# A change to a kernel

A Trainium2 kernel in Tile for eight cores. Each change is traced through the code before it is run; then its result is given, and at the end why.

## The inputs

From the reference program:

~~~python
kernel_name = 'mk_adaln_d1_jaxref_r8_0d9c51'
~~~

The reference program's inputs, by name, type and shape, before any split over the cores:

~~~text
L0_attn_x: bfloat16 [2, 1024, 256]
L0_attn_Wq: bfloat16 [256, 256]
L0_attn_bq: bfloat16 [256]
L0_attn_Wk: bfloat16 [256, 256]
L0_attn_bk: bfloat16 [256]
L0_attn_Wv: bfloat16 [256, 256]
L0_attn_bv: bfloat16 [256]
L0_attn_Wo: bfloat16 [256, 256]
L0_attn_bo: bfloat16 [256]
L0_ffn_gate_w: bfloat16 [32, 256]
L0_ffn_w1: bfloat16 [32, 256, 176]
L0_ffn_w2: bfloat16 [32, 176, 256]
L0_ffn_w3: bfloat16 [32, 256, 176]
L0_ffn_sw1: bfloat16 [256, 352]
L0_ffn_sw2: bfloat16 [352, 256]
L0_ffn_sw3: bfloat16 [256, 352]
L0_c: bfloat16 [2, 256]
L0_wmod: bfloat16 [256, 1536]
~~~

## The kernel

This version passes the check below. Parts that the changes do not touch are left out, as marked.

~~~python
import numpy as np
import concourse.bass as bass
import concourse.tile as tile
from concourse import mybir
import ml_dtypes
BF = mybir.dt.bfloat16
F32 = mybir.dt.float32
ACTF = mybir.ActivationFunctionType
ALU = mybir.AluOpType
AX = mybir.AxisListType
GROUPS = [list(range(8))]
NE = 32
NI = 176
# ... lines 14 to 24 left out
def _tables():
    bf = ml_dtypes.bfloat16
    ratio = np.float32(2.0 ** (-8.0 / 16))
    slopes = (ratio ** np.arange(1, 17, dtype=np.float32)).astype(np.float32)
    dist = np.arange(1 - 1024, 1, dtype=np.float32)
    auxr = np.zeros((8, 7, 1024), np.float32)
    for g in range(8):
        auxr[g, 0] = 1.0
        for h in range(2):
            v = (np.float32(4.0) * slopes[2 * g + h] * dist).astype(np.float32)
            hi = v.astype(bf).astype(np.float32)
            r = v - hi
            mid = r.astype(bf).astype(np.float32)
            lo = r - mid
            auxr[g, 1 + 3 * h] = hi
            auxr[g, 2 + 3 * h] = mid
            auxr[g, 3 + 3 * h] = lo
    auxl = np.zeros((7, 128), np.float32)
    for h in range(2):
        q0, k0 = 32 * h, 64 + 32 * h
        auxl[0, q0 + 16:q0 + 19] = 1.0
        auxl[0, k0 + 19:k0 + 22] = 1.0
        auxl[1 + 3 * h, q0 + 19] = -1.0
        for i in range(3):
            auxl[1 + 3 * h + i, k0 + 16 + i] = 1.0
    cw = np.zeros((8, 2, 16), np.float32)
    for p in range(8):
        cw[p, 0, 0:8] = np.arange(8) < p
        cw[p, 1, 0:8] = 1.0
        cw[p, 1, 8:16] = np.arange(8) < p
    ident = np.eye(128, dtype=np.float32)
    neg = -30000.0
    mkk = np.tril(np.full((128, 128), neg, np.float32), -1)
    tri = np.triu(np.ones((128, 128), np.float32), 1)
    ones = np.ones((128, 128), np.float32)
    sel = np.zeros((128, 128), np.float32)
# ... lines 61 to 63 left out
    mats = np.stack([ident, mkk, ones, tri, sel, mkk.T], axis=1)
    cw = np.ascontiguousarray(np.broadcast_to(cw[:, None], (8, 128, 2, 16)))
    return auxr.astype(bf), auxl.astype(bf), cw, mats.astype(bf)
def kernel(tc, ins, outs):
# ... lines 68 to 72 left out
    auxl_d = nc.inline_tensor(auxl_np, name="auxltab")
    cw_d = nc.inline_tensor(cw_np, name="cwtab")
    negi_d = nc.inline_tensor(np.ascontiguousarray(np.broadcast_to(-np.arange(1, 33, dtype=np.float32), (128, 32))), name="negitab")
    mats_d = nc.inline_tensor(mats_np, name="matstab")
    from contextlib import ExitStack
    with ExitStack() as st:
        sb = st.enter_context(tc.sbuf_pool(name="sb", bufs=1))
# ... lines 80 to 88 stand in the diff
                inc = cc.remote_dma_broadcast_einops(dst, src, remote_sem=r, **kw)
                cc.wait_inc(r, inc, acquire=[dst])
        pid = nc.sync.partition_id()
        xo = sb.tile([128, 2, 256], BF, name="xo")
        nc.sync.dma_start(out=xo[:], in_=x[:, bass.ds(pid * 128, 128), :].rearrange("b p d -> p b d"))
        c2 = sb.tile([2, 256], BF, name="c2")
        nc.scalar.dma_start(out=c2[:], in_=ins["L0_c"][:, :])
        mats = sb.tile([128, 6, 128], BF, name="mats")
        nc.scalar.dma_start(out=mats[:], in_=mats_d[:, :, :])
        ident, mkk, ones, tri, sel, mkq = [mats[:, i, :] for i in range(6)]
        wmod = sb.tile([128, 2, 1536], BF, name="wmod")
        wmsrc = ins["L0_wmod"].rearrange("(j p) m -> p j m", p=128)
        nc.scalar.dma_start(out=wmod[:, :, 0:512], in_=wmsrc[:, :, 0:512])
        auxr = sb.tile([7, 1024], BF, name="auxr")
        nc.sync.dma_start(out=auxr[:], in_=auxr_d[bass.ds(pid, 1), :, :].rearrange("g p t -> p (g t)"))
        auxl = sb.tile([7, 128], BF, name="auxl")
        nc.scalar.dma_start(out=auxl[:], in_=auxl_d[:, :])
        brow = sb.tile([1, 2, 32], BF, name="brow")
        wqkv = sb.tile([128, 3, 2, 32], BF, name="wqkv")
        for i, n in enumerate(["Wq", "Wk", "Wv"]):
# ... lines 109 to 115 stand in the diff
        nc.sync.dma_start(out=bvc[:], in_=ins["L0_attn_bv"].rearrange("(j p) -> p j", p=128))
        bor = sb.tile([1, 256], BF, name="bor")
        nc.sync.dma_start(out=bor[:], in_=ins["L0_attn_bo"].rearrange("(o m) -> o m", o=1))
        gw = sb.tile([32, 256], BF, name="gw")
        nc.sync.dma_start(out=gw[:], in_=ins["L0_ffn_gate_w"][:, :])
        cwt = sb.tile([128, 2, 16], F32, name="cwt")
# ... lines 122 to 125 left out
        w2s = sb.tile([128, 47, 256], BF, name="w2s")
        sw13 = sb.tile([128, 2, 2, 352], BF, name="sw13")
        w2flat = ins["L0_ffn_w2"].rearrange("e i d -> (e i) d")
        def load_w13(e0):
            return [nc.sync.dma_start(
                out=w13[:, wi, e0:e0 + 8, :],
                in_=ins["L0_ffn_" + n][e0:e0 + 8].rearrange("e (p j) i -> p e (j i)", j=2))
                for wi, n in enumerate(["w1", "w3"])]
        def load_w2(c0):
            return [nc.sync.dma_start(out=w2s[:, c0:c0 + 11, :],
                                      in_=w2flat[c0 * 128:(c0 + 11) * 128, :].rearrange("(c p) d -> p c d", p=128))]
        for wi, n in enumerate(["sw1", "sw3"]):
            nc.sync.dma_start(out=sw13[:, wi], in_=ins["L0_ffn_" + n].rearrange("(p j) i -> p j i", j=2))
        nc.sync.dma_start(out=w2s[:, 44:46, :], in_=ins["L0_ffn_sw2"][0:256, :].rearrange("(c p) d -> p c d", p=128))
        nc.sync.dma_start(out=w2s[0:96, 46, :], in_=ins["L0_ffn_sw2"][256:352, :])
        mrk = sb.tile([1, 4], BF, name="mrk")
        def gated(slot, src, loads):
            m = nc.gpsimd.tensor_copy(out=mrk[:, slot:slot + 1], in_=src)
# ... lines 144 to 166 stand in the diff
        scT = sb.tile([128, 2, 2], BF, name="scT")
        nc.vector.tensor_copy(out=scT[:], in_=ptp[:, 0:8].rearrange("p (j k) -> p j k", j=2)[:, :, 0:2])
        pm1 = sm("pm1")
# ... lines 170 to 207 stand in the diff
                in_=wqkv[:, i].rearrange("p j (h r) -> p j h r", h=2))
# ... lines 209 to 289 stand in the diff
            for h in range(2):
                for qi in range(8):
                    sp = big("sp")
                    n = (qi + 1) * 128
                    for c0 in range(0, n, 512):
                        w = min(512, n - c0)
                        nc.tensor.matmul(sp[:, c0:c0 + w], lhsT=qT[b][:, qi * 128:(qi + 1) * 128], rhs=kT[b][:, h, c0:c0 + w], start=True, stop=True)
                    nc.vector.tensor_tensor(out=sp[:, n - 128:n], in0=sp[:, n - 128:n], in1=mkq, op=ALU.add)
                    mf = wk.tile([128, 1], F32, name="mf")
                    nc.vector.tensor_reduce(out=mf[:], in_=sp[:, 0:n], axis=AX.X, op=ALU.max)
                    c = 32 * h + 20
                    nc.vector.tensor_copy(out=mcol[:, qi, c:c + 1], in_=mf[:])
                    nc.vector.tensor_tensor(out=mcol[:, qi, c + 1:c + 2], in0=mf[:], in1=mcol[:, qi, c:c + 1], op=ALU.subtract)
            for hf in range(2):
                pmx = sm("pmx")
                for t in range(4):
                    nc.tensor.matmul(pmx[:, t * 128:(t + 1) * 128], lhsT=mcol[:, 4 * hf + t, :], rhs=ident, start=True, stop=True)
                hs = slice(hf * 512, hf * 512 + 512)
                nc.vector.tensor_tensor(out=qT[b][:, hs], in0=qT[b][:, hs], in1=pmx[:], op=ALU.subtract)
            pcs = [sm("pcs") for _ in range(2)]
            for h in range(2):
                for ki in range(8):
                    sp = big("sp")
                    k0 = ki * 128
                    for c0 in range(k0 // 512 * 512, 1024, 512):
                        c1 = max(c0, k0)
                        nc.tensor.matmul(sp[:, c1:c0 + 512], lhsT=kT[b][:, h, k0:k0 + 128], rhs=qT[b][:, c1:c0 + 512], start=True, stop=True)
                    nc.vector.tensor_tensor(out=sp[:, k0:k0 + 128], in0=sp[:, k0:k0 + 128], in1=mkk, op=ALU.add)
                    p = wk.tile([128, 1024], BF, name="pTs", tag="pT%d" % (ki % 2), bufs=1)
                    nc.scalar.activation(p[:, k0:1024], sp[:, k0:1024], ACTF.Exp, scale=0.25)
                    for c0 in range(k0 // 512 * 512, 1024, 512):
                        c1 = max(c0, k0)
                        nc.tensor.matmul(pcs[c0 // 512][32 * h:32 * h + 17, c1 - c0:512], lhsT=vau[b][:, ki, h, :], rhs=p[:, c1:c0 + 512], start=ki == 0, stop=ki == 4 * (c0 // 512) + 3)
            cx = wk.tile([64, 1024], BF, name="cx", bufs=1)
            for h in range(2):
                for c in range(2):
                    nc.vector.tensor_copy(out=cx[32 * h:32 * h + 17, c * 512:c * 512 + 512], in_=pcs[c][32 * h:32 * h + 17, :])
            pcx = sm("pcx", BF)
            pcxv = pcx[:].rearrange("p (t r) -> p t r", t=8)
            for t in range(8):
                for h in range(2):
                    hs = slice(32 * h, 32 * h + 17)
                    nc.tensor.transpose(pcxv[:, t, 32 * h:32 * h + 17], cx[hs, t * 128:(t + 1) * 128], ident[hs, hs])
            for h in range(2):
                rlf = wk.tile([128, 8], F32, name="rl")
                nc.vector.reciprocal(out=rlf[:], in_=pcxv[:, :, 32 * h + 16])
# ... lines 336 to 418 stand in the diff
            mk = sb.tile([128, 32], BF, name="mk%d" % b)
            m8 = sb.tile([128, 8], F32, name="m8%d" % b)
# ... lines 421 to 458 stand in the diff
                    for j in range(2):
                        if gi == 16:
                            rhs = sw13[:, wi, j, :]
                        else:
                            rhs = w13[:, wi, 2 * gi:2 * gi + 2, j * NI:(j + 1) * NI]
# ... lines 464 to 469 stand in the diff
                    for k in range(2):
                        e = 2 * gi + k
                        nc.vector.scalar_tensor_tensor(out=hw[:, e * NI:(e + 1) * NI], in0=hh[:, 512 + k * NI:512 + (k + 1) * NI],
                                                       scalar=wg[b][:, e:e + 1], in1=s[:, k * NI:(k + 1) * NI], op0=ALU.mult, op1=ALU.mult)
            def tr(chunks):
                ptm = sm("ptm", BF)
# ... lines 476 to 515 stand in the diff
            nc.vector.tensor_tensor(out=ob[:], in0=yo[:], in1=x1[:, b, :], op=ALU.add)
            coll(every[:, b], ob[:], repeat="R p f -> S p R f")
# ... lines 518 to 527 stand in the diff
~~~

## The check

Each version is built for the chip and then run in the instruction-level simulator with its race detector on. The run must end, and the outputs must be finite and agree with the reference within bounds. A version can fail by a data race, a semaphore race, a deadlock, NaN or inf, wrong values, a read of memory that it has not written, or a refusal by the build. The simulator fills memory that was never written with NaN and refuses most reads of bytes that still belong to an earlier tile. Tile gives a tile its slot at its first write; tiles of one tag take their slots in the order in which the code first writes them, while other ready work may be reordered; a deadlock over slots is found when the kernel is built.

## Change 1, to the kernel above

~~~diff
--- before.py
+++ after.py
@@ -80,9 +80,9 @@
         wk = st.enter_context(tc.sbuf_pool(name="wk", bufs=2))
         ps = st.enter_context(tc.psum_pool(name="ps", bufs=1))
         def big(name):
-            return ps.tile([128, 1024], F32, name=name, tag="big", bufs=2)
+            return ps.tile([128, 1024], F32, name=name, tag="big", bufs=3)
         def sm(name, dt=F32):
-            return ps.tile([128, 512 if dt == F32 else 1024], dt, name=name, tag="sm", bufs=4)
+            return ps.tile([128, 512 if dt == F32 else 1024], dt, name=name, tag="sm", bufs=2)
         def coll(dst, src, **kw):
             with tc.collective(replica_groups=GROUPS, shared_outs=[dst], sems=1) as cc:
                 (r,) = cc.sems
@@ -109,7 +109,8 @@
             nc.sync.dma_start(out=wqkv[:, i], in_=ins["L0_attn_" + n].rearrange("(j p) m -> p j m", p=128))
         for i, n in enumerate(["bq", "bk"]):
             nc.sync.dma_start(out=brow[:, i, :], in_=ins["L0_attn_" + n].rearrange("(o m) -> o m", o=1))
-        nc.scalar.dma_start(out=wmod[:, :, 512:1536], in_=wmsrc[:, :, 512:1536])
+        def wload2():
+            nc.scalar.dma_start(out=wmod[:, :, 512:1536], in_=wmsrc[:, :, 512:1536])
         wo = sb.tile([128, 2, 256], BF, name="wo")
         nc.sync.dma_start(out=wo[:], in_=ins["L0_attn_Wo"].rearrange("(j p) m -> p j m", p=128))
         bvc = sb.tile([128, 2], BF, name="bvc")
@@ -144,23 +145,68 @@
             for fn, i in loads:
                 for d in fn(i):
                     tc.add_manual_dep(d.ins, m.ins.name, mybir.DependencyInfo(mybir.DependencyClass.Sync, mybir.DependencyReason.DATA), reason="weights behind the exchange")
+        done = {}
+        heap = []
+        def start(t, gen):
+            heap.append([t, len(heap), gen])
+        def run():
+            waiting = []
+            now = 0.0
+            while heap or waiting:
+                assert heap, [w[0] for w in waiting]
+                heap.sort(key=lambda e: (e[0], e[1]))
+                t, i, gen = heap.pop(0)
+                now = max(now, t)
+                try:
+                    r = next(gen)
+                except StopIteration:
+                    r = None
+                if isinstance(r, str):
+                    if r in done:
+                        heap.append([now, i, gen])
+                    else:
+                        waiting.append((r, i, gen))
+                elif r is not None:
+                    heap.append([now + r, i, gen])
+                for w in [w for w in waiting if w[0] in done]:
+                    waiting.remove(w)
+                    heap.append([now, w[1], w[2]])
+        def half(name, dt=F32):
+            t = big(name)
+            return t[:, 0:512] if dt == F32 else t[:].bitcast(dt)[:, 0:1024]
+        junk = sb.tile([1, 8], F32, name="junk")
+        nc.vector.memset(junk[:], 0.0)
+        nc.scalar.activation(junk[:], junk[:], ACTF.Tanh)
+        wqp = sb.tile([128, 2, 128], BF, name="wqp")
+        nc.vector.memset(wqp[:], 0.0)
         mhalf = sb.tile([128, 8], F32, name="mhalf")
         nc.vector.memset(mhalf[:], -0.5)
-        wqp = sb.tile([128, 2, 128], BF, name="wqp")
-        nc.vector.memset(wqp[:], 0.0)
+        euler = sb.tile([128, 32], F32, name="euler")
+        nc.vector.memset(euler[:], float(np.e))
         vau, kz = [], []
         for b in range(2):
-            z = sb.tile([128, 2, 1024], BF, name="kz%d" % b)
-            nc.gpsimd.memset(z[:], 0.0)
-            kz.append(z)
             v = sb.tile([128, 8, 2, 17], BF, name="vau%d" % b)
-            nc.gpsimd.memset(v[:], 1.0)
+            nc.vector.memset(v[:], 1.0)
             vau.append(v)
+            kz.append(sb.tile([128, 2, 1024], BF, name="kz%d" % b))
+        nc.gpsimd.memset(kz[0][:], 0.0)
+        wload2()
         th = sb.tile([2, 256], F32, name="th")
         nc.scalar.activation(th[:], c2[:], ACTF.Tanh, scale=0.5)
         sc = sb.tile([2, 256], BF, name="sc")
         nc.vector.scalar_tensor_tensor(out=th[:], in0=th[:], scalar=1.0, in1=c2[:], op0=ALU.add, op1=ALU.mult)
         nc.vector.tensor_scalar_mul(out=sc[:], in0=th[:], scalar1=0.5)
+        def rstd(dst, var):
+            nc.vector.tensor_scalar_add(out=dst, in0=var, scalar1=1e-5)
+            nc.gpsimd.tensor_tensor(out=dst, in0=dst, in1=mhalf[:, 0:dst.shape[1]], op=ALU.pow)
+        stt = sb.tile([128, 2, 6], F32, name="stt")
+        mv = sb.tile([128, 2, 2], F32, name="mv")
+        rs = sb.tile([128, 2], F32, name="rs")
+        for b in range(2):
+            nc.vector.bn_stats(out=stt[:, b, :], in_=xo[:, b, :])
+        for b in range(2):
+            nc.vector.bn_aggr(out=mv[:, b, :], in_=stt[:, b, :])
+        rstd(rs[:], mv[:, :, 1])
         ptp = sm("ptp", BF)
         for j in range(2):
             nc.tensor.transpose(ptp[:, 4 * j:4 * j + 2], sc[:, j * 128:(j + 1) * 128], ident[0:2, 0:2])
@@ -170,38 +216,33 @@
         for k in range(4):
             for j in range(2):
                 nc.tensor.matmul(pm1[:, 2 * k:2 * k + 2], lhsT=wmod[:, j, k * 128:(k + 1) * 128], rhs=scT[:, j, :], start=j == 0, stop=j == 1)
+        xn = sb.tile([128, 2, 256], BF, name="xn")
+        for b in range(2):
+            nc.vector.tensor_scalar(out=xn[:, b, :], in0=xo[:, b, :], scalar1=mv[:, b, 0:1], scalar2=rs[:, b:b + 1], op0=ALU.subtract, op1=ALU.mult)
         sac = sb.tile([128, 2, 2], F32, name="sac")
         cac = sb.tile([128, 2, 2], F32, name="cac")
         pm1v = pm1[:, 0:8].rearrange("p (k j r) -> p k j r", k=2, j=2)
         nc.vector.tensor_copy(out=sac[:], in_=pm1v[:, 0])
         nc.vector.tensor_scalar_add(out=cac[:], in0=pm1v[:, 1], scalar1=1.0)
-        def layernorm(src, dst, nt, tag):
-            stt = sb.tile([128, nt, 6], F32, name="stt" + tag)
-            mv = sb.tile([128, nt, 2], F32, name="mv" + tag)
-            rs = sb.tile([128, nt], F32, name="rs" + tag)
-            for t in range(nt):
-                nc.vector.bn_stats(out=stt[:, t, :], in_=src(t))
-                nc.vector.bn_aggr(out=mv[:, t, :], in_=stt[:, t, :])
-            nc.vector.tensor_scalar_add(out=rs[:], in0=mv[:, :, 1], scalar1=1e-5)
-            nc.gpsimd.tensor_tensor(out=rs[:], in0=rs[:], in1=mhalf[:, 0:nt], op=ALU.pow)
-            for t in range(nt):
-                nc.vector.tensor_scalar(out=dst(t), in0=src(t), scalar1=mv[:, t, 0:1], scalar2=rs[:, t:t + 1], op0=ALU.subtract, op1=ALU.mult)
         hTall = []
         for b in range(2):
-            xn = sb.tile([128, 256], BF, name="xn%d" % b)
-            layernorm(lambda t: xo[:, b, :], lambda t: xn[:], 1, "a%d" % b)
-            pt = sm("pt", BF)
+            pt = half("pt", BF)
             hTo = sb.tile([128, 2, 128], BF, name="hTo%d" % b)
             for j in range(2):
-                nc.tensor.transpose(pt[:, j * 128:(j + 1) * 128], xn[:, j * 128:(j + 1) * 128], ident)
-            nc.vector.tensor_scalar(out=hTo[:, 0, :], in0=pt[:, 0:128], scalar1=cac[:, 0, b:b + 1], scalar2=sac[:, 0, b:b + 1], op0=ALU.mult, op1=ALU.add)
-            nc.scalar.activation(hTo[:, 1, :], pt[:, 128:256], ACTF.Identity, scale=cac[:, 1, b:b + 1], bias=sac[:, 1, b:b + 1])
+                nc.tensor.transpose(pt[:, j * 128:(j + 1) * 128], xn[:, b, j * 128:(j + 1) * 128], ident)
+            for j in range(2):
+                if (j + b) % 2 == 0:
+                    nc.vector.tensor_scalar(out=hTo[:, j, :], in0=pt[:, j * 128:(j + 1) * 128], scalar1=cac[:, j, b:b + 1], scalar2=sac[:, j, b:b + 1], op0=ALU.mult, op1=ALU.add)
+                else:
+                    nc.scalar.activation(hTo[:, j, :], pt[:, j * 128:(j + 1) * 128], ACTF.Identity, scale=cac[:, j, b:b + 1], bias=sac[:, j, b:b + 1])
             ha = sb.tile([128, 8, 256], BF, name="hTall%d" % b)
+            hTall.append((ha, hTo))
+        def gather_h(b):
+            ha, hTo = hTall[b]
             coll(ha[:], hTo[:].rearrange("p j t -> p (j t)"), repeat="R p f -> S p R f")
-            hTall.append(ha)
-        pw = ps.tile([128, 512], F32, name="pw", tag="sm", bufs=4)
-        for i in range(14):
-            nc.tensor.matmul(pw[:], lhsT=ident, rhs=mats[:, 0:4, :], start=True, stop=True)
+        gather_h(0)
+        nc.gpsimd.memset(kz[1][:], 0.0)
+        gather_h(1)
         for i in range(2):
             nc.vector.tensor_copy(
                 out=wqp[:, :, 64 * i:64 * i + 64].rearrange("p j (h r) -> p j h r", h=2)[:, :, :, 0:16],
@@ -209,81 +250,96 @@
             nc.vector.tensor_copy(
                 out=auxl[0:1, 64 * i:64 * i + 64].rearrange("p (h r) -> p h r", h=2)[:, :, 0:16],
                 in_=brow[:, i, :].rearrange("p (h r) -> p h r", h=2))
-        gated(0, hTall[1][0:1, 0, 0:1], [(load_w13, 0), (load_w13, 8)])
-        qT, kT = [], []
+        pw = big("pw")
+        for i in range(8):
+            nc.tensor.matmul(pw[:, 0:512], lhsT=ident, rhs=mats[:, 0:4, :], start=True, stop=True)
+        scB = sb.tile([128, 2, 2, 128], BF, name="scB")
+        gab = sb.tile([128, 2, 2, 256], F32, name="gab")
+        sbc = sb.tile([128, 2, 2], F32, name="sbc")
+        cbc = sb.tile([128, 2, 2], F32, name="cbc")
+        gT = sb.tile([128, 2, 32], BF, name="gT")
+        bop = sb.tile([1, 256], BF, name="bop")
+        gs = sb.tile([128, 2, 256], F32, name="gs")
+        g2 = sb.tile([128, 2, 256], F32, name="g2")
+        for j in range(2):
+            nc.vector.tensor_copy(out=scB[:, j], in_=scT[:, j, :].unsqueeze(2).to_broadcast([128, 2, 128]))
+        def gains(gi, off):
+            pg = half("pg")
+            for b in range(2):
+                for j in range(2):
+                    nc.tensor.matmul(pg[:, b * 256:(b + 1) * 256], lhsT=scB[:, j, b], rhs=wmod[:, j, off:off + 256], start=j == 0, stop=j == 1)
+            pgv = pg.rearrange("p (b d) -> p b d", b=2)
+            nc.vector.tensor_scalar_mul(out=g2[:], in0=pgv, scalar1=2.0)
+            nc.vector.tensor_scalar(out=gs[:], in0=g2[:], scalar1=0.0, scalar2=-0.5, op0=ALU.is_ge, op1=ALU.add)
+            nc.vector.scalar_tensor_tensor(out=g2[:], in0=g2[:], scalar=-1.0, in1=g2[:], op0=ALU.mult, op1=ALU.max)
+            nc.vector.scalar_tensor_tensor(out=gab[:, gi], in0=g2[:], scalar=0.5, in1=gs[:], op0=ALU.max, op1=ALU.mult)
+        def mod2():
+            gains(0, 512)
+            yield 1.5
+            pm2 = half("pm2")
+            for k, off in enumerate([768, 1024]):
+                for jd in range(2):
+                    for j in range(2):
+                        nc.tensor.matmul(pm2[:, (2 * k + jd) * 2:(2 * k + jd) * 2 + 2],
+                                         lhsT=wmod[:, j, off:off + 256].rearrange("p (q j) -> p j q", j=2)[:, jd, :],
+                                         rhs=scT[:, j, :], start=j == 0, stop=j == 1)
+            pm2v = pm2[:, 0:8].rearrange("p (k j r) -> p k j r", k=2, j=2)
+            nc.vector.tensor_copy(out=sbc[:], in_=pm2v[:, 0])
+            nc.vector.tensor_scalar_add(out=cbc[:], in0=pm2v[:, 1], scalar1=1.0)
+            pgt = half("pgt", BF)
+            for j in range(2):
+                nc.tensor.transpose(pgt[:, j * 32:(j + 1) * 32], gw[:, :].rearrange("e (q j) -> e j q", j=2)[:, j, :], ident[0:32, 0:32])
+            nc.vector.tensor_copy(out=gT[:], in_=pgt[:, 0:64].rearrange("p (j e) -> p j e", j=2))
+            pbo = half("pbo")
+            for j in range(2):
+                nc.tensor.matmul(pbo[0:1, 0:256], lhsT=bvc[:, j:j + 1], rhs=wo[:, j, :], start=j == 0, stop=False)
+            nc.tensor.matmul(pbo[0:1, 0:256], lhsT=ones[0:1, 0:1], rhs=bor[:, :], start=False, stop=True)
+            nc.vector.tensor_copy(out=bop[:], in_=pbo[0:1, 0:256])
+            yield 1.0
+        def mod3():
+            gains(1, 1280)
+            yield 1.0
+        ENG = [mybir.EngineType.PE, mybir.EngineType.Activation, mybir.EngineType.DVE]
+        qT = [sb.tile([128, 1024], BF, name="qk%d" % b) for b in range(2)]
+        kT = kz
         sq = [sb.tile([128, 1024], BF, name="sq%d" % b) for b in range(2)]
-        for b in range(2):
-            q = sb.tile([128, 1024], BF, name="qk%d" % b)
-            k = kz[b]
+        oks = [sb.tile([1, 1], mybir.dt.int32, name="ok%d" % b) for b in range(2)]
+        def qkv(b):
+            ha = hTall[b][0]
             for hf in range(2):
                 cs = slice(hf * 512, hf * 512 + 512)
-                pqk = sm("pqk")
-                nc.tensor.matmul(pqk[:], lhsT=auxl[:, :], rhs=auxr[:, cs], start=True, stop=False)
+                pqk = half("pqk")
+                nc.tensor.matmul(pqk, lhsT=auxl[:, :], rhs=auxr[:, cs], start=True, stop=False)
                 for j in range(2):
-                    nc.tensor.matmul(pqk[:].rearrange("p (r t) -> p r t", r=4), lhsT=wqp[:, j, :],
-                                     rhs=hTall[b][:, 4 * hf:4 * hf + 4, j * 128:(j + 1) * 128], start=False, stop=j == 1)
-                nc.vector.tensor_copy(out=q[:, cs], in_=pqk[:])
-                nc.scalar.activation(sq[b][:, cs], pqk[:], ACTF.Square)
-                nc.scalar.copy(k[0:32, 0, cs], pqk[64:96, :])
-                nc.vector.tensor_copy(out=k[32:64, 1, cs], in_=pqk[96:128, :])
-            pv = sm("pv")
+                    nc.tensor.matmul(pqk.rearrange("p (r t) -> p r t", r=4), lhsT=wqp[:, j, :],
+                                     rhs=ha[:, 4 * hf:4 * hf + 4, j * 128:(j + 1) * 128], start=False, stop=j == 1)
+                nc.vector.tensor_copy(out=qT[b][:, cs], in_=pqk)
+                nc.scalar.copy(kT[b][0:32, 0, cs], pqk[64:96, :])
+                nc.vector.tensor_copy(out=kT[b][32:64, 1, cs], in_=pqk[96:128, :])
+                yield 0.7
+            pv = half("pv")
             for t in range(8):
                 for j in range(2):
-                    nc.tensor.matmul(pv[:, t * 32:(t + 1) * 32], lhsT=hTall[b][:, t, j * 128:(j + 1) * 128], rhs=wqkv[:, 2, j], start=j == 0, stop=j == 1)
+                    nc.tensor.matmul(pv[:, t * 32:(t + 1) * 32], lhsT=ha[:, t, j * 128:(j + 1) * 128], rhs=wqkv[:, 2, j], start=j == 0, stop=j == 1)
             nc.vector.tensor_copy(out=vau[b][:, :, :, 0:16], in_=pv[:, 0:256].rearrange("p (t h r) -> p t h r", t=8, h=2))
-            qT.append(q)
-            kT.append(k)
-        ENG = [mybir.EngineType.PE, mybir.EngineType.Activation, mybir.EngineType.DVE]
+            done["qkv%d" % b] = 1
         def scores_ok(b):
-            pn = sm("pn")
+            yield "qkv%d" % b
+            nc.vector.tensor_tensor(out=sq[b][:], in0=qT[b][:], in1=qT[b][:], op=ALU.mult)
+            yield 0.8
+            pn = half("pn")
             for t in range(8):
                 nc.tensor.matmul(pn[:, t * 4:t * 4 + 4], lhsT=sq[b][:, t * 128:(t + 1) * 128], rhs=sel[:, 0:4], start=True, stop=True)
             mx = sb.tile([128, 2], BF, name="mx%d" % b)
             nc.vector.tensor_reduce(out=mx[:], in_=pn[:, 0:32].rearrange("p (t w h) -> p w t h", w=2, h=2), axis=AX.XY, op=ALU.max)
+            yield 0.8
             for w in range(2):
                 nc.tensor.matmul(pn[0:1, 128 + w * 128:256 + w * 128], lhsT=mx[:, w:w + 1], rhs=ident, start=True, stop=True)
             m1 = sb.tile([1, 2], F32, name="m1%d" % b)
             nc.vector.tensor_reduce(out=m1[:], in_=pn[0:1, 128:384].rearrange("p (w t) -> p w t", w=2), axis=AX.X, op=ALU.max)
-            ok = sb.tile([1, 1], mybir.dt.int32, name="ok%d" % b)
             nc.vector.scalar_tensor_tensor(out=m1[:, 0:1], in0=m1[:, 0:1], scalar=1.0, in1=m1[:, 1:2], op0=ALU.mult, op1=ALU.mult)
-            nc.vector.tensor_scalar(out=ok[:], in0=m1[:, 0:1], scalar1=57600.0, scalar2=None, op0=ALU.is_le)
-            return ok
-        def attend(b, q, ctx):
-            pT = {}
-            pctx, pcv = {}, {}
-            for h in range(2):
-                pctx[h] = sm("pctx")
-                pcv[h] = pctx[h][:, 0:136].rearrange("p (t r) -> p t r", t=8)
-            combos = [[(0, 0)], [(0, 1), (0, 7)], [(0, 2), (0, 6)], [(0, 3), (0, 5)], [(0, 4), (1, 4)],
-                      [(1, 0)], [(1, 1), (1, 7)], [(1, 2), (1, 6)], [(1, 3), (1, 5)]]
-            for ci, combo in enumerate(combos):
-                sp = big("sp")
-                p = wk.tile([128, 1024], BF, name="pT%d" % ci, tag="pT%d" % ci, bufs=1)
-                off = 0
-                for h, ki in combo:
-                    n = 1024 - ki * 128
-                    pT[(h, ki)] = p[:, off:off + n]
-                    c0 = 0
-                    while c0 < n:
-                        w = min(n - c0, 512 - (off + c0) % 512)
-                        first = c0 == 0
-                        nc.tensor.matmul(sp[:, off + c0:off + c0 + w], lhsT=kT[b][:, h, ki * 128:(ki + 1) * 128],
-                                         rhs=q[:, ki * 128 + c0:ki * 128 + c0 + w], start=True, stop=not first)
-                        if first:
-                            nc.tensor.matmul(sp[:, off:off + 128], lhsT=ident, rhs=mkk, start=False, stop=True)
-                        c0 += w
-                    off += n
-                nc.scalar.activation(p[:, 0:off], sp[:, 0:off], ACTF.Exp, scale=0.25)
-                if ci in (4, 8):
-                    h = 0 if ci == 4 else 1
-                    for qi in range(8):
-                        for kk in range(qi + 1):
-                            nc.tensor.matmul(pcv[h][:, qi, :], lhsT=pT[(h, kk)][:, (qi - kk) * 128:(qi - kk + 1) * 128],
-                                             rhs=vau[b][:, kk, h, :], start=kk == 0, stop=kk == qi)
-                    rl = wk.tile([128, 8], F32, name="rl")
-                    nc.vector.reciprocal(out=rl[:], in_=pcv[h][:, :, 16])
-                    nc.vector.tensor_tensor(out=ctx[:, :, 16 * h:16 * h + 16], in0=pcv[h][:, :, 0:16],
-                                            in1=rl[:].unsqueeze(2).to_broadcast([128, 8, 16]), op=ALU.mult)
+            nc.vector.tensor_scalar(out=oks[b][:], in0=m1[:, 0:1], scalar1=57600.0, scalar2=None, op0=ALU.is_le)
+            done["ok%d" % b] = 1
         def attend_true_max(b, ctx):
             mcol = wk.tile([128, 8, 128], BF, name="mcol", bufs=1)
             nc.vector.memset(mcol[:], 0.0)
@@ -336,83 +392,107 @@
                 nc.vector.tensor_tensor(out=ctx[:, :, 16 * h:16 * h + 16], in0=pcxv[:, :, 32 * h:32 * h + 16],
                                         in1=rlf[:].unsqueeze(2).to_broadcast([128, 8, 16]), op=ALU.mult)
         ctxs = [sb.tile([128, 8, 32], BF, name="ctx%d" % b) for b in range(2)]
-        def attention(b):
-            with tc.high_priority():
-                ok = scores_ok(b)
-            attend(b, qT[b], ctxs[b])
-            okr = nc.values_load(ok[0:1, 0:1], engines=ENG)
+        COMBOS = [[(0, 0)], [(0, 1), (0, 7)], [(0, 2), (0, 6)], [(0, 3), (0, 5)], [(0, 4), (1, 4)],
+                  [(1, 0)], [(1, 1), (1, 7)], [(1, 2), (1, 6)], [(1, 3), (1, 5)]]
+        def attend(b):
+            q, ctx = qT[b], ctxs[b]
+            yield "qkv%d" % b
+            if b:
+                yield "exp0"
+            pT = {}
+            pctx = sm("pctx")
+            pcv = [pctx[:, 136 * h:136 * h + 136].rearrange("p (t r) -> p t r", t=8) for h in range(2)]
+            def scores(ci):
+                sp = big("sp")
+                off = 0
+                for h, ki in COMBOS[ci]:
+                    n = 1024 - ki * 128
+                    c0 = 0
+                    while c0 < n:
+                        w = min(n - c0, 512 - (off + c0) % 512)
+                        first = c0 == 0
+                        nc.tensor.matmul(sp[:, off + c0:off + c0 + w], lhsT=kT[b][:, h, ki * 128:(ki + 1) * 128],
+                                         rhs=q[:, ki * 128 + c0:ki * 128 + c0 + w], start=True, stop=not first)
+                        if first:
+                            nc.tensor.matmul(sp[:, off:off + 128], lhsT=ident, rhs=mkk, start=False, stop=True)
+                        c0 += w
+                    off += n
+                p = wk.tile([128, 1024], BF, name="pT%d" % ci, tag="pT%d" % ci, bufs=1)
+                nc.scalar.activation(p[:, 0:off], sp[:, 0:off], ACTF.Exp, scale=0.25)
+                off = 0
+                for h, ki in COMBOS[ci]:
+                    pT[(h, ki)] = p[:, off:off + 1024 - ki * 128]
+                    off += 1024 - ki * 128
+            def values(h, q0, q1):
+                for qi in range(q0, q1):
+                    for kk in range(qi + 1):
+                        nc.tensor.matmul(pcv[h][:, qi, :], lhsT=pT[(h, kk)][:, (qi - kk) * 128:(qi - kk + 1) * 128],
+                                         rhs=vau[b][:, kk, h, :], start=kk == 0, stop=kk == qi)
+                if q1 == 8:
+                    rl = wk.tile([128, 8], F32, name="rl")
+                    nc.vector.reciprocal(out=rl[:], in_=pcv[h][:, :, 16])
+                    nc.vector.tensor_tensor(out=ctx[:, :, 16 * h:16 * h + 16], in0=pcv[h][:, :, 0:16],
+                                            in1=rl[:].unsqueeze(2).to_broadcast([128, 8, 16]), op=ALU.mult)
+            for ci in range(9):
+                scores(ci)
+                yield 0.95
+                if ci == 6:
+                    values(0, 0, 5)
+                elif ci == 7:
+                    values(0, 5, 8)
+            done["exp%d" % b] = 1
+            yield 0.5 if b else 1.2
+            values(1, 0, 5)
+            yield 0.3
+            values(1, 5, 8)
+            yield "ok%d" % b
+            yield 0.3
+            okr = nc.values_load(oks[b][0:1, 0:1], engines=ENG)
             with tc.If(okr < 1):
                 attend_true_max(b, ctxs[b])
-        scB = sb.tile([128, 2, 2, 128], BF, name="scB")
-        gab = sb.tile([128, 2, 2, 256], F32, name="gab")
-        sbc = sb.tile([128, 2, 2], F32, name="sbc")
-        cbc = sb.tile([128, 2, 2], F32, name="cbc")
-        gT = sb.tile([128, 2, 32], BF, name="gT")
-        bop = sb.tile([1, 256], BF, name="bop")
-        def mod2():
-            for j in range(2):
-                nc.vector.tensor_copy(out=scB[:, j], in_=scT[:, j, :].unsqueeze(2).to_broadcast([128, 2, 128]))
-            gs = sb.tile([128, 2, 256], F32, name="gs")
-            g2 = sb.tile([128, 2, 256], F32, name="g2")
-            for gi, off in enumerate([512, 1280]):
-                pg = sm("pg")
-                for b in range(2):
-                    for j in range(2):
-                        nc.tensor.matmul(pg[:, b * 256:(b + 1) * 256], lhsT=scB[:, j, b], rhs=wmod[:, j, off:off + 256], start=j == 0, stop=j == 1)
-                pgv = pg[:].rearrange("p (b d) -> p b d", b=2)
-                nc.vector.tensor_scalar_mul(out=g2[:], in0=pgv, scalar1=2.0)
-                nc.vector.tensor_scalar(out=gs[:], in0=g2[:], scalar1=0.0, scalar2=-0.5, op0=ALU.is_ge, op1=ALU.add)
-                nc.vector.scalar_tensor_tensor(out=g2[:], in0=g2[:], scalar=-1.0, in1=g2[:], op0=ALU.mult, op1=ALU.max)
-                nc.vector.scalar_tensor_tensor(out=gab[:, gi], in0=g2[:], scalar=0.5, in1=gs[:], op0=ALU.max, op1=ALU.mult)
-            pm2 = sm("pm2")
-            for k, off in enumerate([768, 1024]):
-                for jd in range(2):
-                    for j in range(2):
-                        nc.tensor.matmul(pm2[:, (2 * k + jd) * 2:(2 * k + jd) * 2 + 2],
-                                         lhsT=wmod[:, j, off:off + 256].rearrange("p (q j) -> p j q", j=2)[:, jd, :],
-                                         rhs=scT[:, j, :], start=j == 0, stop=j == 1)
-            pm2v = pm2[:, 0:8].rearrange("p (k j r) -> p k j r", k=2, j=2)
-            nc.vector.tensor_copy(out=sbc[:], in_=pm2v[:, 0])
-            nc.vector.tensor_scalar_add(out=cbc[:], in0=pm2v[:, 1], scalar1=1.0)
-            pgt = sm("pgt", BF)
-            for j in range(2):
-                nc.tensor.transpose(pgt[:, j * 32:(j + 1) * 32], gw[:, :].rearrange("e (q j) -> e j q", j=2)[:, j, :], ident[0:32, 0:32])
-            nc.vector.tensor_copy(out=gT[:], in_=pgt[:, 0:64].rearrange("p (j e) -> p j e", j=2))
-            pbo = sm("pbo")
-            for j in range(2):
-                nc.tensor.matmul(pbo[0:1, 0:256], lhsT=bvc[:, j:j + 1], rhs=wo[:, j, :], start=j == 0, stop=False)
-            nc.tensor.matmul(pbo[0:1, 0:256], lhsT=ones[0:1, 0:1], rhs=bor[:, :], start=False, stop=True)
-            nc.vector.tensor_copy(out=bop[:], in_=pbo[0:1, 0:256])
+            done["ctx%d" % b] = 1
         x1 = sb.tile([128, 2, 256], F32, name="x1")
         h2T = [sb.tile([128, 2, 128], BF, name="h2T%d" % b) for b in range(2)]
         wg = [sb.tile([128, 32], F32, name="wg%d" % b) for b in range(2)]
         cna = [sb.tile([128, 8, 32], BF, name="cna%d" % b) for b in range(2)]
         def mid(b):
+            yield "ctx%d" % b
             cr = sb.tile([128, 8, 32], BF, name="cr%d" % b)
             coll(cr[:], ctxs[b][:], rearrange="R p S f -> S p R f")
             if b == 0:
                 gated(1, cr[0:1, 0, 0:1], [(load_w2, 0), (load_w2, 11), (load_w13, 16)])
+            yield 2.0
             cT = sb.tile([128, 256], BF, name="cT%d" % b)
-            pct = sm("pct", BF)
+            pct = half("pct", BF)
             for j in range(2):
                 nc.tensor.transpose(pct[:, j * 128:(j + 1) * 128], cr[:, 4 * j:4 * j + 4, :].rearrange("p r f -> p (r f)"), ident)
             nc.vector.tensor_copy(out=cT[:], in_=pct[:, 0:256])
-            po = sm("po")
+            yield 0.7
+            po = half("po")
             nc.tensor.matmul(po[:, 0:256], lhsT=ones[0:1, :], rhs=bop[:, :], start=True, stop=False)
             for j in range(2):
                 nc.tensor.matmul(po[:, 0:256], lhsT=cT[:, j * 128:(j + 1) * 128], rhs=wo[:, j, :], start=False, stop=j == 1)
             xx = x1[:, b, :]
             nc.vector.tensor_tensor(out=xx, in0=po[:, 0:256], in1=gab[:, 0, b, :], op=ALU.mult)
             nc.vector.tensor_tensor(out=xx, in0=xx, in1=xo[:, b, :], op=ALU.add)
+            stt = sb.tile([128, 6], F32, name="sttb%d" % b)
+            mv = sb.tile([128, 2], F32, name="mvb%d" % b)
+            rs = sb.tile([128, 1], F32, name="rsb%d" % b)
+            nc.vector.bn_stats(out=stt[:], in_=xx)
+            nc.vector.bn_aggr(out=mv[:], in_=stt[:])
+            rstd(rs[:], mv[:, 1:2])
             xn2 = sb.tile([128, 2, 128], BF, name="xn2%d" % b)
-            layernorm(lambda t: xx, lambda t: xn2[:].rearrange("p j q -> p q j"), 1, "b%d" % b)
-            pt2 = sm("pt2", BF)
+            nc.vector.tensor_scalar(out=xn2[:].rearrange("p j q -> p q j"), in0=xx, scalar1=mv[:, 0:1], scalar2=rs[:], op0=ALU.subtract, op1=ALU.mult)
+            yield 2.7
+            pt2 = half("pt2", BF)
             for j in range(2):
                 nc.tensor.transpose(pt2[:, j * 128:(j + 1) * 128], xn2[:, j, :], ident)
             for j in range(2):
                 nc.vector.tensor_scalar(out=h2T[b][:, j, :], in0=pt2[:, j * 128:(j + 1) * 128],
                                         scalar1=cbc[:, j, b:b + 1], scalar2=sbc[:, j, b:b + 1], op0=ALU.mult, op1=ALU.add)
-            plg = sm("plg")
+            done["h2T%d" % b] = 1
+            yield 0.9
+            plg = half("plg")
             for j in range(2):
                 nc.tensor.matmul(plg[:, 0:32], lhsT=h2T[b][:, j, :], rhs=gT[:, j, :], start=j == 0, stop=j == 1)
             ew = sb.tile([128, 32], F32, name="ew%d" % b)
@@ -421,38 +501,48 @@
             nm = sb.tile([128, 1], F32, name="nm%d" % b)
             ssum = sb.tile([128, 1], F32, name="ssum%d" % b)
             key = sb.tile([128, 32], F32, name="key%d" % b)
-            nc.vector.tensor_reduce(out=nm[:], in_=plg[:, 0:32], axis=AX.X, op=ALU.max, negate=True)
-            nc.scalar.activation(ew[:], plg[:, 0:32], ACTF.Exp, bias=nm[:], accum_out=ssum[:])
+            nc.vector.tensor_reduce(out=nm[:], in_=plg[:, 0:32], axis=AX.X, op=ALU.max)
+            nc.vector.tensor_scalar(out=ew[:], in0=plg[:, 0:32], scalar1=nm[:], scalar2=None, op0=ALU.subtract)
+            nc.gpsimd.tensor_tensor(out=ew[:], in0=euler[:], in1=ew[:], op=ALU.pow)
+            nc.vector.tensor_reduce(out=ssum[:], in_=ew[:], axis=AX.X, op=ALU.add)
             nc.vector.reciprocal(out=ssum[:], in_=ssum[:])
             nc.vector.tensor_scalar(out=ew[:], in0=ew[:], scalar1=ssum[:], scalar2=None, op0=ALU.mult)
             nc.vector.scalar_tensor_tensor(out=key[:], in0=ew[:], scalar=TINY, in1=negi[:], op0=ALU.is_lt, op1=ALU.mult)
             nc.vector.tensor_tensor(out=key[:], in0=key[:], in1=ew[:], op=ALU.add)
             nc.vector.max(out=m8[:], in_=key[:])
             nc.vector.tensor_scalar(out=mk[:], in0=key[:], scalar1=m8[:, 5:6], scalar2=None, op0=ALU.is_ge)
-            pcn = sm("pcn")
+            yield 2.2
+            pcn = half("pcn")
             nc.tensor.matmul(pcn[:, 0:32], lhsT=ones, rhs=mk[:], start=True, stop=True)
+            nc.tensor.matmul(pcn[:, 32:64], lhsT=tri, rhs=mk[:], start=True, stop=True)
             cnt = sb.tile([128, 32], BF, name="cnt%d" % b)
+            bas = sb.tile([128, 32], F32, name="bas%d" % b)
+            bas2 = sb.tile([128, 32], F32, name="basl%d" % b)
             nc.vector.tensor_copy(out=cnt[:], in_=pcn[:, 0:32])
-            nc.tensor.matmul(pcn[:, 32:64], lhsT=tri, rhs=mk[:], start=True, stop=True)
+            nc.vector.tensor_copy(out=bas2[:], in_=pcn[:, 32:64])
             coll(cna[b][:], cnt[:], repeat="R p f -> S p R f")
             if b == 0:
                 gated(2, cna[b][0:1, 0, 0:1], [(load_w13, 24), (load_w2, 22), (load_w2, 33)])
             nc.vector.tensor_tensor(out=wg[b][:], in0=ew[:], in1=mk[:], op=ALU.mult)
-            bas = sb.tile([128, 32], F32, name="bas%d" % b)
+            yield 1.8
             tmpc = sb.tile([128, 32, 8 + 8 * b], F32, name="tmpc%d" % b)
             for bb in range(b + 1):
                 nc.vector.tensor_tensor(out=tmpc[:, :, 8 * bb:8 * bb + 8], in0=cna[bb][:].rearrange("p r e -> p e r"),
                                         in1=cwt[:, b, 8 * bb:8 * bb + 8].unsqueeze(1).to_broadcast([128, 32, 8]), op=ALU.mult)
             nc.vector.tensor_reduce(out=bas[:], in_=tmpc[:], axis=AX.X, op=ALU.add)
-            nc.vector.tensor_tensor(out=bas[:], in0=pcn[:, 32:64], in1=bas[:], op=ALU.add)
+            nc.vector.tensor_tensor(out=bas[:], in0=bas2[:], in1=bas[:], op=ALU.add)
             nc.vector.scalar_tensor_tensor(out=wg[b][:], in0=bas[:], scalar=CAP, in1=wg[b][:], op0=ALU.is_lt, op1=ALU.mult)
+            done["wg%d" % b] = 1
         every = sb.tile([128, 2, 8, 256], BF, name="every")
         def experts(b):
-            y = sm("y")
+            yield "h2T%d" % b
+            if b:
+                yield "moe0"
             hw = wk.tile([128, 34 * NI], BF, name="hw")
-            order = [16] + list(range(16))
-            ndone = 0
+            y = None
             hts = {}
+            st8 = {"n": 0}
+            slots = {}
             def l1(gi):
                 hh = big("hh")
                 for wi in range(2):
@@ -464,6 +554,9 @@
                         nc.tensor.matmul(hh[:, wi * 512:wi * 512 + 352], lhsT=h2T[b][:, j, :], rhs=rhs, start=j == 0, stop=j == 1)
                 s = wk.tile([128, 352], BF, name="silu", bufs=3)
                 nc.scalar.activation(s[:], hh[:, 0:352], ACTF.Silu)
+                slots[gi] = (hh, s)
+            def gate(gi):
+                hh, s = slots.pop(gi)
                 if gi == 16:
                     nc.vector.tensor_tensor(out=hw[:, 32 * NI:34 * NI], in0=hh[:, 512:864], in1=s[:], op=ALU.mult)
                 else:
@@ -476,40 +569,55 @@
                 hTm = wk.tile([128, 4, 128], BF, name="hTm", bufs=6)
                 for i, c in enumerate(chunks):
                     hts[c] = hTm[:, i, :]
-                for i, c in enumerate(chunks):
                     w = min(128, 34 * NI - c * 128)
                     nc.tensor.transpose(ptm[0:w, i * 128:(i + 1) * 128], hw[:, c * 128:c * 128 + w], ident)
-                w = min(128, 34 * NI - chunks[-1] * 128)
-                if w < 128:
-                    for i, c in enumerate(chunks):
-                        ww = min(128, 34 * NI - c * 128)
-                        nc.scalar.copy(hTm[0:ww, i, :], ptm[0:ww, i * 128:(i + 1) * 128])
+                if min(128, 34 * NI - chunks[-1] * 128) < 128:
+                    n = len(chunks) - 1
+                    nc.scalar.copy(hTm[:, 0:n, :], ptm[:, 0:n * 128].rearrange("p (c t) -> p c t", t=128))
+                    nc.scalar.copy(hTm[0:96, n, :], ptm[0:96, n * 128:(n + 1) * 128])
                 else:
                     nc.scalar.copy(hTm[:, 0:len(chunks), :], ptm[:, 0:len(chunks) * 128].rearrange("p (c t) -> p c t", t=128))
-            state = {"n": 0}
             def l2(chunks):
                 for c in chunks:
                     w = min(128, 34 * NI - c * 128)
-                    nc.tensor.matmul(y[:, 0:256], lhsT=hts[c][0:w, :], rhs=w2s[0:w, c, :], start=state["n"] == 0, stop=state["n"] == 46)
-                    state["n"] += 1
+                    nc.tensor.matmul(y[:, 0:256], lhsT=hts[c][0:w, :], rhs=w2s[0:w, c, :], start=st8["n"] == 0, stop=st8["n"] == 46)
+                    st8["n"] += 1
             l1(16)
+            gate(16)
+            yield 0.6
             l1(0)
-            tr([44, 45, 46])
-            pend = [[44, 45, 46]]
+            yield 0.6
+            l1(1)
+            yield "wg%d" % b
+            y = sm("y")
+            gate(0)
+            pend = []
             avail = 0
-            for gi in range(1, 17):
+            for gi in range(2, 19):
                 if gi < 16:
                     l1(gi)
-                while (avail + 4) * 128 <= gi * 2 * NI:
-                    ch = list(range(avail, avail + 4))
+                if gi - 1 < 16:
+                    gate(gi - 1)
+                if gi == 2:
+                    tr([44, 45, 46])
+                    pend.append([44, 45, 46])
+                ready = min(gi - 1, 16)
+                new = []
+                while (avail + 4) * 128 <= ready * 2 * NI:
+                    new.append(list(range(avail, avail + 4)))
+                    avail += 4
+                for ch in new:
                     tr(ch)
-                    pend.append(ch)
-                    avail += 4
-                    if len(pend) > 1:
-                        l2(pend.pop(0))
+                if pend:
+                    l2(pend.pop(0))
+                pend += new
+                if gi == 15:
+                    done["moe%d" % b] = 1
+                yield 1.05
             while pend:
                 l2(pend.pop(0))
-            assert avail == 44, avail
+            assert avail == 44 and st8["n"] == 47, (avail, st8)
+            yield 0.3
             yo = wk.tile([128, 256], F32, name="yo")
             ob = wk.tile([128, 256], BF, name="ob")
             nc.vector.tensor_tensor(out=yo[:], in0=y[:, 0:256], in1=gab[:, 1, b, :], op=ALU.mult)
@@ -518,10 +626,21 @@
             ov = out[b].rearrange("(r p) d -> p r d", p=128)
             nc.sync.dma_start(out=ov[:, 0:4], in_=every[:, b, 0:4, :])
             nc.scalar.dma_start(out=ov[:, 4:8], in_=every[:, b, 4:8, :])
-        mod2()
-        attention(0)
-        mid(0)
-        attention(1)
-        mid(1)
-        experts(0)
-        experts(1)
+        def w_first():
+            gated(0, hTall[1][0][0:1, 0, 0:1], [(load_w13, 0), (load_w13, 8)])
+            yield 0.1
+        with tc.manual_schedule():
+            start(18.0, mod2())
+            start(20.0, qkv(0))
+            start(22.0, w_first())
+            start(22.5, scores_ok(0))
+            start(23.9, qkv(1))
+            start(21.5, attend(0))
+            start(25.5, scores_ok(1))
+            start(25.0, attend(1))
+            start(28.0, mod3())
+            start(30.0, mid(0))
+            start(30.0, mid(1))
+            start(30.0, experts(0))
+            start(30.0, experts(1))
+            run()
~~~

### Trace

1. The hunks in the diff's order.
 - PSUM tags: `big` goes from 2 to 3 slots of two banks, `sm` from 4 to 2 slots of one bank.
 - The second `wmod` load is wrapped in `wload2`.
 - A generator scheduler (`heap`, `done`, `run`), `half`, `junk` and `euler` are added. `kz`/`vau` memsets are moved, `rstd` replaces `layernorm`, and `xn` covers both batches.
 - `hTall` becomes pairs with `gather_h`. `mod2`/`mod3`, `qkv` and `scores_ok` become generators using `half`.
 - `attend` becomes a generator with one `pctx`, `pT%d` tags and the `tc.If` inside it.
 - `mid` becomes a generator, and its exp becomes a pow on GpSimd.
 - `experts` splits `l1` from `gate`, and `y` is taken later.
 - The tail starts thirteen generators under `tc.manual_schedule()`.

2. PSUM space: 3·2 + 2·1 = 8 banks, exactly the eight that the Trainium skill's PSUM page gives. `half` uses a `big` slot; `t[:].bitcast(dt)[:, 0:1024]` is 2 KiB, the first bank. It fits.

3. Early reads. `rs` is written by `rstd(rs[:], mv[:, :, 1])`, with `mhalf` memset before it. `wmod[:, :, 512:1536]` is written by the `wload2()` call, before `gains` is run. `kz[1]` is memset before `qkv(1)`. `junk` is memset before its Tanh. Every new name has its writer ahead of its reader.

4. New operands. The GpSimd pow in `mid` has `euler` and `ew` as inputs, both SBUF; `plg` is read by VectorE only, so the no-PSUM rule for GpSimd holds. `sq` is now an SBUF product of `qT`, written by `qkv`. The exponents are at most 0 after the max is subtracted, so the pow stays finite.

5. `pctx` now holds both heads, at columns 0–135 and 136–271 of one bank. Does one group's start damage another? The Trainium skill (PSUM) says a first matmul clears bits over the bank, not data. Each `qi` group runs `kk` from 0 to `qi` and closes before the next begins, on one engine in order. No open group is cleared.

6. The generator order, by the numbers in the code. `mod2` runs at 18.0, 19.5, 20.5. `qkv(0)` runs at 20.0, 20.7, 21.4 and sets `qkv0`. `attend(0)` starts at 21.5 and emits `scores(ci)` at 21.5 + 0.95·ci: `scores(6)` at 27.20, `values(0, 0, 5)` and `scores(7)` at 28.15, `values(0, 5, 8)` and `scores(8)` at 29.10. At 30.05 it sets `exp0` and yields 1.2. `scores_ok(0)` runs at 22.5, 23.3, 24.1 and sets `ok0`. `qkv(1)` runs at 23.9, 24.6, 25.3.

7. `attend(1)` passes `qkv1`, then waits on `yield "exp0"`. It is put back at `now` = 30.05. Its `scores(0)` is therefore emitted at 30.05, `scores(1)` at 31.00, `scores(2)` at 31.95. Meanwhile `attend(0)` emits `values(1, 0, 5)` at 31.25, `values(1, 5, 8)` at 31.55, finds `ok0` done, yields 0.3 and emits `with tc.If(okr < 1):` with `attend_true_max(0)` at 31.85. The If of batch 0 thus lies after `scores(1)` and before `scores(2)` of batch 1.

8. Which slots does that If need? Its body, not changed, has `p = wk.tile([128, 1024], BF, name="pTs", tag="pT%d" % (ki % 2), bufs=1)`, tags `pT0` and `pT1`, one slot each. `scores` has `p = wk.tile([128, 1024], BF, name="pT%d" % ci, tag="pT%d" % ci, bufs=1)`. Same pool, same tags. At 30.05 and 31.00 batch 1 wrote its `pT0` and `pT1`. Are those tiles dead at 31.85? They hold (0,0), (0,1) and (0,7) of batch 1, and their only readers are the `values(0, ...)` matmuls of batch 1, emitted at 30.05 + 7·0.95 = 36.70 and at 37.65. They are live.

9. So the If's first `nc.scalar.activation(p[:, k0:1024], ...)` needs `pT0` released by PE matmuls emitted after the If. Inside the If the PE reads `p`, and ENG includes PE, so the PE must pass the If before reaching those matmuls. That is a cycle in the written order. That the branch is not taken at run time does not matter, since its instructions are built and need slots.

10. Could reordering lift the batch 1 `values` above the If? They write `pctx` of batch 1, tag `sm`, first written at 36.70. The If first writes `pmx`, `pcs` and `pcx`, also tag `sm`, in code order before it. Tiles of one tag are first written in code order, so batch 1's `pctx` must follow the If's `sm` tiles. An If is one unit that other work cannot be interleaved with. The cycle stays: the If waits for `pT0`, `pT0` waits for `values(0, ...)`, those wait for `pctx`, and `pctx` waits for the If. The old code finished `attention(0)` before `attention(1)`, so it had no such overlap.

11. The If of batch 1 comes at 39.70. `mid(0)` runs at 31.85, 33.85, 34.55, 37.25, 38.15, 40.35, 42.15, so `experts(0)` holds `hh` of groups 0 and 1 from 38.45 and waits for `wg0` until 42.15. One `big` slot is left, and the If's `sp` tiles use it one after another. `y` of batch 0 is not yet written, so both `sm` slots are free for `pcs`. This one closes.

12. The experts: `gi` = 15 of batch 0 falls at 42.15 + 13·1.05 = 55.80 and sets `moe0`. Batch 1 writes its `y` at 58.05 and wants another `ptm` at 59.10, while batch 0's `y` is read at 60.30. Both `sm` slots are taken for a while. The reader is on VectorE, whose queue up to it needs only `gate(3)` and `gate(4)`. `l1(4)` precedes the blocked transpose on the PE, so hardware queues could drain. How the builder treats it is not shown; this is a lesser doubt.

13. The chunk counts: `avail` reaches 44 at `gi` = 17, since 16·352 = 5632 = 44·128, and `l2` runs 47 times. Chunk 46 has 96 rows, matched by `hTm[0:96, n, :]`. Correct.

14. Ranking: the `pT0`/`pT1` cycle between the If of batch 0 and the batch 1 scores is certain from the printed times and tags, and is met at build. The `sm` squeeze of step 12 is later and only possible. Nothing found before it gives wrong data. The forecast is a deadlock over slots.

Verdict before the run: it deadlocks (chance of passing: 8 in 100).

### Result

The version deadlocked.

~~~text
concourse.bass_interp.DeadlockException: Deadlock detected!
Tile pTs_711 (needed by I-570, BassTileConditionalBlock from kernel.py::451) is waiting for a slot of tag 'pT0' of pool 'wk' (bufs=1); all of that tag's slots are held by pT0_516.
If the tiles on a line above must be live at the same time, raise bufs= for their tag or give some of them another tag.
Core 0, ins I-850, InstRemoteDMABroadcastHostgenTriggerAnt from kernel.py::89 deadlocked waiting for instruction I-846, InstTensorTensor from kernel.py::392 to complete in instruction I-850
Core 0, ins I-850, InstRemoteDMABroadcastHostgenTriggerAnt from kernel.py::89 deadlocked waiting for instruction I-843, InstTensorTensor from kernel.py::392 to complete in instruction I-850
Core 0, ins I-851, InstRemoteWaitInc from kernel.py::90 deadlocked waiting for instruction I-850, InstRemoteDMABroadcastHostgenTriggerAnt from kernel.py::89 to complete in instruction I-851
Core 0, ins I-852, InstTensorCopy from kernel.py::144 deadlocked waiting for instruction I-851, InstRemoteWaitInc from kernel.py::90 to complete in instruction I-852
Core 0, ins I-853, InstDMACopy from kernel.py::136 deadlocked waiting for instruction I-852, InstTensorCopy from kernel.py::144 to complete in instruction I-853
Core 0, ins I-854, InstDMACopy from kernel.py::136 deadlocked waiting for instruction I-852, InstTensorCopy from kernel.py::144 to complete in instruction I-854
Core 0, ins I-854, InstDMACopy from kernel.py::136 deadlocked waiting for instruction I-853, InstDMACopy from kernel.py::136 to start in instruction I-854
Core 0, ins I-855, InstDMACopy from kernel.py::131 deadlocked waiting for instruction I-852, InstTensorCopy from kernel.py::144 to complete in instruction I-855
Core 0, ins I-855, InstDMACopy from kernel.py::131 deadlocked waiting for instruction I-854, InstDMACopy from kernel.py::136 to start in instruction I-855
Core 0, ins I-856, InstDMACopy from concourse/kernels/
~~~

## Trying a fix

Step 8 found it: pTs_711 is the `p` of `attend_true_max(0)`, and pT0_516 holds batch 1's (0, 0). The branch needs two tags with no live tile there: `pT7` and `pT8`. Step 12's squeeze also closes: batch 1's `y` is first written at 57.00, before batch 0's last `ptm` at 57.90.

~~~diff
--- before.py
+++ after.py
@@ -372,5 +372,5 @@
                         nc.tensor.matmul(sp[:, c1:c0 + 512], lhsT=kT[b][:, h, k0:k0 + 128], rhs=qT[b][:, c1:c0 + 512], start=True, stop=True)
                     nc.vector.tensor_tensor(out=sp[:, k0:k0 + 128], in0=sp[:, k0:k0 + 128], in1=mkk, op=ALU.add)
-                    p = wk.tile([128, 1024], BF, name="pTs", tag="pT%d" % (ki % 2), bufs=1)
+                    p = wk.tile([128, 1024], BF, name="pTs", tag="pT%d" % (7 + ki % 2), bufs=1)
                     nc.scalar.activation(p[:, k0:1024], sp[:, k0:1024], ACTF.Exp, scale=0.25)
                     for c0 in range(k0 // 512 * 512, 1024, 512):
@@ -590,4 +590,6 @@
             l1(1)
             yield "wg%d" % b
+            if b:
+                yield "y0"
             y = sm("y")
             gate(0)
@@ -622,4 +624,5 @@
             ob = wk.tile([128, 256], BF, name="ob")
             nc.vector.tensor_tensor(out=yo[:], in0=y[:, 0:256], in1=gab[:, 1, b, :], op=ALU.mult)
+            done["y%d" % b] = 1
             nc.vector.tensor_tensor(out=ob[:], in0=yo[:], in1=x1[:, b, :], op=ALU.add)
             coll(every[:, b], ob[:], repeat="R p f -> S p R f")
~~~

At 31.85 batch 0's `pT7` and `pT8` have had their last readers at 31.55, and batch 1 writes them only at 36.70 and 37.65, so the branch can take them without more SBUF. Waiting for `y0` leaves one `sm` slot for `ptm` and holds just two `big` slots. The second If still fits with one `big` slot. What remains open is a fault that the stopped build hid, such as a race. Chance of passing: 66 in 100.

The patched version deadlocked.

~~~text
concourse.bass_interp.DeadlockException: Deadlock detected!
Tile sp_1063 (needed by I-1060, BassTileConditionalBlock from kernel.py::451) is waiting for a slot of tag 'big' of pool 'ps' (bufs=3); only 2 of that tag's slots are held (by hh_1009, hh_983), but this control-flow block can't start until as many are free as its body uses.
If the tiles on a line above must be live at the same time, raise bufs= for their tag or give some of them another tag.
Core 0, ins I-1340, InstRemoteDMABroadcastHostgenTriggerAnt from kernel.py::89 deadlocked waiting for instruction I-1336, InstTensorTensor from kernel.py::392 to complete in instruction I-1340
Core 0, ins I-1340, InstRemoteDMABroadcastHostgenTriggerAnt from kernel.py::89 deadlocked waiting for instruction I-1333, InstTensorTensor from kernel.py::392 to complete in instruction I-1340
[cut]
~~~

### A second try, on top of the first

The run shows that the slot `pT0` is cured and that a fault behind it now shows. The printed part of the cut message names tag `big`: the block at kernel.py::451 needs sp_1063, while hh_1009 and hh_983 hold two of three slots, and it starts only when as many are free as its body uses. One free slot is too few, so step 11 and the first forecast were wrong. Recounted: `experts(0)` writes `hh` of groups 0 and 1 at 37.85 and 38.45. Their readers, `gate(0)` and `gate(1)`, come at 42.15, after the If of batch 1 at 39.70. The repair can bring that If first with every `big` slot free. Waiting for `ctx1` before `l1(0)` does so; `l1(16)` may stay, since `gate(16)` follows at once.

~~~diff
--- before.py
+++ after.py
@@ -586,4 +586,5 @@
             gate(16)
             yield 0.6
+            yield "ctx1"
             l1(0)
             yield 0.6
~~~

`l1(0)` now comes at 39.70, just after the If sets `ctx1`, and `l1(1)` at 40.30, both ahead of `wg0` at 42.15, so the later order stays as counted. Every `big` tile emitted before that If has its readers before it too, even if the body wants all three slots. For batch 1 `ctx1` is long done. The `y0` wait has not been reached by a finished build, and a race could still show, which keeps the chance below certainty. Chance of passing: 75 in 100.

The patched version passed the check.

The run confirms the four hunks of the two patches together; the patched version was not run on a chip. The patch cures the slot cycles, but no run tested the `y0` wait alone. It gives up emitting `l1(0)` and `l1(1)` of batch 0 before batch 1's If, and batch 1's expert steps from 57.00 wait until 60.30. "Every `big` slot free" is what the block needs: by the message as many must be free as its body uses, and `attend_true_max` uses more `sp` tiles than the tag has slots. The number of `sp` tiles in `attend_true_max` is another place to mend.

## Why change 1 failed

The first cycle follows from the written order, which `tc.manual_schedule()` keeps on each engine and in which batch 1's `values` stand behind the If, and from two rules, which the messages and the code bear out: a tag with `bufs=1` has one slot, and an If is one unit that other work cannot be interleaved with. Before the change, `attention(0)` ended with its If before `attention(1)` wrote any tile of these tags.

The second run gives a further rule. A control-flow block starts only when as many slots of a tag are free as its body uses for tiles that it first writes. That the body uses its `sp` tiles one after another does not make one free slot enough. Before the change both Ifs came before any `l1`, since `mid(1)` and the two calls of `experts` followed `attention(1)`, so no `hh` tile waited across an If.

On a chip. The build stops while the instructions are being ordered, so no program exists and nothing reaches a chip.

The trace in hindsight. Steps 7 to 9 decided it and hold. The message names the two tiles, though not their batches.

Step 11 is false where it says "This one closes": the second run deadlocked over `big` at the If of batch 1. Its times and its count of one slot left hold, but the block cannot start with that one slot. Its claim about `sm` meets no objection in the runs, since `pctx` of batch 1 has its last readers ahead of the If.

Step 10's `sm` order is not a second cycle but one link that keeps batch 1's `values` behind the If when other work may be reordered. Tag `big` gives another: `values(0, 0, 5)` reads what `scores(2)` to `scores(4)` made, and their `sp` tiles follow the If's in code order. The message shows neither link.

Step 12 is false, and so is step 14 in calling it only possible. Batch 1 first writes its `y` at 57.00, in its `gi` = 2 turn, and would want its next `ptm` at 58.05. Step 12 overlooked batch 0's last `tr`, for chunks 40 to 43, at 57.90 (`gi` = 17). That `ptm` needs an `sm` slot while the two `y` tiles hold both. Batch 0's `y` cannot be finished without those chunks, and batch 1's `y` cannot be finished without `ptm` tiles that come later still. By the slot rule this is a further cycle. The patched version's `yield "y0"` before `y = sm("y")` removes it; no run shows it alone.

To carry over. When a change interleaves two batches that ran one after the other, list every tag that a `tc.If` body allocates. At the point where the If is emitted, check that no live tile whose readers are still to come, of either batch, holds a slot that the block needs, and count the slots that the whole body uses as needed free before the block starts.
